# A change to a kernel

A Trainium2 kernel in raw Bass. Each change is traced through the code before it is run; then its result is given, and at the end why.

## The inputs

From the reference program:

~~~python
kernel_name = 'mk_perceiver_d2_seqx_r2_dd84e4'
~~~

The reference program's inputs, by name, type and shape:

~~~text
x: float32 [1, 512, 512]
ctx_1024: float32 [1, 8192, 512]
pos_BxS2: int32 [1, 8192]
mask_Bx1xSxS2_ik1: int32 [1, 1, 512, 8192]
L0_xattn_Wv: float32 [32, 32]
L0_xattn_Wk: float32 [32, 32]
L0_xattn_Wq: float32 [32, 32]
L0_xattn_Wo: float32 [512, 512]
L0_xattn_bo: float32 [512]
L0_attn_in_proj_w: float32 [512, 2048]
L0_attn_conv_w: float32 [1024, 4]
L0_attn_conv_b: float32 [1024]
L0_attn_x_proj_w: float32 [1024, 64]
L0_attn_dt_proj_w: float32 [32, 1024]
L0_attn_dt_proj_b: float32 [1024]
L0_attn_A_log: float32 [1024, 16]
L0_attn_D: float32 [1024]
L0_attn_out_proj_w: float32 [1024, 512]
L0_attn_ln_g: float32 [512]
L0_attn_ln_b: float32 [512]
L0_ffn_gate_w: float32 [8, 512]
L0_ffn_gate_bias: float32 [8]
L0_ffn_Wu: float32 [8, 2048, 512]
L0_ffn_bu: float32 [8, 2048]
L0_ffn_Wd: float32 [8, 512, 2048]
L0_ffn_bd: float32 [8, 512]
L0_ffn_sWu: float32 [2048, 512]
L0_ffn_sbu: float32 [2048]
L0_ffn_sWd: float32 [512, 2048]
L0_ffn_sbd: float32 [512]
L1_xattn_Wq: float32 [512, 512]
L1_xattn_Wk: float32 [512, 512]
L1_xattn_Wv: float32 [512, 512]
L1_xattn_Wo: float32 [512, 512]
L1_xattn_bo: float32 [512]
L1_attn_slope_rate: float32 [8, 1, 1]
L1_attn_qkvu_w: float32 [2048, 512]
L1_attn_qkvu_b: float32 [2048]
L1_attn_out_w: float32 [512, 512]
L1_attn_out_b: float32 [512]
L1_attn_theta: float32 [8, 1, 64]
L1_ffn_w_qkv: float32 [512, 1536]
L1_ffn_w_o: float32 [512, 512]
L1_ffn_g1: float32 [512]
L1_ffn_b1: float32 [512]
L1_ffn_wg: float32 [512, 8]
L1_ffn_w1: float32 [8, 512, 2048]
L1_ffn_bb1: float32 [8, 2048]
L1_ffn_w2: float32 [8, 2048, 512]
L1_ffn_bb2: float32 [8, 512]
L1_ffn_g2: float32 [512]
L1_ffn_b2: float32 [512]
~~~

## The kernel

This version passes the check below. Parts that the changes do not touch are left out, as marked.

~~~python
from contextlib import ExitStack
import concourse.bass as bass
from concourse import mybir
F32 = mybir.dt.float32
F32R = mybir.dt.float32r
BF16 = mybir.dt.bfloat16
F8 = mybir.dt.float8e4
I32 = mybir.dt.int32
ALU = mybir.AluOpType
ACT = mybir.ActivationFunctionType
AXIS_X = mybir.AxisListType.X
P = 128
T = 512
# ... lines 14 to 38 left out
class Kernel:
# ... lines 40 to 43 left out
        self.ctx = ctx
# ... lines 45 to 54 left out
    def sbuf(self, ctx, name, shape, dt):
        self.ntmp += 1
        return ctx.enter_context(self.nc.sbuf_tensor(f"{name}_{self.ntmp}", shape, dt))
    def sem(self, name, keep=False):
        self.ntmp += 1
        s = self.nc.alloc_semaphore(name=f"{name}_{self.ntmp}")
        if not keep:
            self.live.append(s)
        return s
# ... lines 64 to 303 left out
                    e.wait_ge(s_raw[b], 16 * (s // 2 + 1))
                    if s >= 2:
                        e.wait_ge(s_vmm, VT * (s - 1))
                        e.wait_ge(s_k0[b], 32 * (s // 2))
                    e.tensor_copy(cx[b][0][:], raw[b][:]).then_inc(s_cxhi, 1)
                    e.wait_ge(s_cxhi, s + 1)
                    e.tensor_tensor(cx[b][1][:], raw[b][:], cx[b][0][:].bitcast(F32), ALU.subtract).then_inc(s_cxlo, 1)
                for n, part in enumerate((wk, wv)):
                    e.wait_ge(s_whi, n + 1)
                    e.tensor_tensor(part[1][:], w_in[n][:].bitcast(F32), part[0][:].bitcast(F32), ALU.subtract
                                    ).then_inc(s_wlo, 1)
                    if n == 0:
                        split(0)
                for s in range(STEPS):
                    b = s % 2
                    if s + 1 < STEPS:
                        split(s + 1)
                    e.wait_ge(s_m[b], 16 * (s // 2 + 1))
                    e.tensor_scalar(mask_k[:, s * VT:(s + 1) * VT, :], m_raw[b], 0, -1.0, ALU.is_equal, ALU.mult,
                                    saturate=False).then_inc(s_mask, 1)
                    for m in range(DT):
                        e.wait_ge(s_khi, DT * s + m + 1)
                        e.tensor_tensor(kst[b][1][:, m, :], k.bank(m), kst[b][0][:, m, :].bitcast(F32), ALU.subtract
                                        ).then_inc(s_klo, 1)
                    if s == 1:
                        norm.dve_variance(e, k.x)
                        norm.dve_rows(e, xn, k.x)
                    if s == 2:
                        e.wait_ge(s_m4, 1)
                        e.wait_ge(s_clear, 1)
                        for g in range(4):
                            rows = slice(DH * g, DH * (g + 1))
                            e.tensor_copy(m4[rows, rows], k.bank(7)[rows, rows]).then_inc(s_m4c, 1)
                        norm.dve_turned(e, k.xnT)
        k.block_over()
PAIRS = KT // 2
WAVES = KT // 4
OUT_STEP, OUT_BACK = 18, 42
ROWS_STEP, ROWS_BACK = PAIRS - 3, KT
RECS = 8
REC_STEPS = range(OUT_STEP + 2, OUT_STEP + 2 + RECS)
def wave_step(w):
    return 2 * w + 2
def waves_done(g):
    h, p = divmod(g, PAIRS)
    return WAVES * h + p // 2 + 1
class Banks:
    def __init__(self, banks, first, sums):
        self.bank, self.user_before = {}, {}
        self.free_at, self.used = dict.fromkeys(banks, 0), {n: -3 + j for j, n in enumerate(banks)}
        self.user = dict.fromkeys(banks)
        self._take(("rows", 0), 0, 0, first)
        for b in range(H * KT):
            h, t = divmod(b, KT)
            waves = sums.pe_waves(h)
            if t == 2 * OUT_STEP + 2 and h > 0:
                self._take(("out", h - 1), b, KT * h + OUT_BACK)
            if waves and t == 2 * wave_step(waves[0]) + 2:
                self._take(("sums", h), b, KT * h + 2 * wave_step(waves[-1]) + 6 if h + 1 < H else KT * H + 1)
            if t == 2 * ROWS_STEP + 2 and h + 1 < H:
                self._take(("rows", h + 1), b, KT * h + ROWS_BACK)
            self._take(("block", b), b, 0)
        self._take(("out", H - 1), H * KT, 0)
    def _take(self, user, b, back, n=None):
        if n is None:
            n = min((n for n in self.user if self.free_at[n] <= b), key=lambda n: self.used[n])
        self.bank[user], self.user_before[user] = n, self.user[n]
        self.user[n], self.free_at[n], self.used[n] = user, back, b
class Sums:
    def __init__(self, by_dve, waves, by_dma, last_waves, last_by_dma):
        self.by_dve, self.waves, self.last_waves = by_dve, waves, last_waves
        self.dma_tiles, self.last_dma_tiles = by_dma, last_by_dma
        self.dve_adds = max(0, len(by_dve) - 1)
        self.first_two = 0 if by_dve else 1
        self.pool_adds = len(self.by_pool(0)) - self.first_two
    def pe_waves(self, h):
        return self.waves if h + 1 < H else self.last_waves
    def by_dma(self, h):
        return self.dma_tiles if h + 1 < H else self.last_dma_tiles
    def by_pool(self, h):
# ... lines 384 to 391 stand in the diff
        return self.pool_adds * h + max(1, self.by_pool(h).index(p) + 1 - self.first_two)
class KeptRows:
    def __init__(self, k, ctx, bias, rows):
        self.k, self.bias, self.rows = k, bias, rows
        self.row = k.sbuf(ctx, "out_bias", [P, D], F32)
        self.s_row, self.s_sum, self.s_kept = k.sem("s_out_bias"), k.sem("s_x_biased"), k.sem("s_x_kept")
    def sp_load(self, e):
        e.dma_start(self.row[:], self.bias.partition_broadcast(P)).then_inc(self.s_row, 16)
    def pool(self, e, norm):
        e.wait_ge(self.s_row, 16)
        e.wait_ge(norm.s_rows, TT)
        for i in range(TT):
            e.tensor_tensor(self.k.x[:, i, :], self.k.x[:, i, :], self.row[:], ALU.add).then_inc(self.s_sum, 1)
    def sp_store(self, e):
        e.wait_ge(self.s_sum, TT)
        e.dma_start(self.rows, self.k.x[:]).then_inc(self.s_kept, 16)
    def sp_end(self, e):
        e.wait_ge(self.s_kept, 16)
class Queries:
    def __init__(self, k, ctx):
        self.k = k
        self.dram = [k.dram(f"q_{n}_{k.ntmp}", [D, T]) for n in ("hi", "lo")]
        self.part = [k.sbuf(ctx, f"q_{n}", [P, DT, T], F32R) for n in ("hi", "lo")]
        self.s_mm, self.s_hi, self.s_lo = k.sem("s_q_mm"), k.sem("s_q_hi"), k.sem("s_q_lo")
        self.s_out = k.sem("s_q_stored")
    def pe(self, e, terms):
        for c in range(DT):
            matmuls(e, self.k.bank(2 + c), terms(c)).then_inc(self.s_mm, 1)
    def act(self, e):
        for c in range(DT):
            e.wait_ge(self.s_mm, c + 1)
            e.activation(self.part[0][:, c, :], self.k.bank(2 + c), ACT.Copy).then_inc(self.s_hi, 1)
    def dve(self, e):
        for c in range(DT):
            e.wait_ge(self.s_hi, c + 1)
            e.tensor_tensor(self.part[1][:, c, :], self.k.bank(2 + c), self.part[0][:, c, :].bitcast(F32), ALU.subtract
                            ).then_inc(self.s_lo, 1)
    def sp(self, e):
        for n, done in enumerate((self.s_hi, self.s_lo)):
            e.wait_ge(done, DT)
            e.dma_start(self.dram[n].rearrange("(c p) t -> p c t", p=P), self.part[n][:].bitcast(F32)
                        ).then_inc(self.s_out, 16)
        e.wait_ge(self.s_out, 32)
def cross_attention(k, ctx, q_hi_lo, k_hi_lo, v_heads, wo, w_out, x_rows, comb, scale, masks, attT):
    nc = k.nc
    masked = masks is not None
    rows_m = slice(QROWS, QROWS + 2)
    n_q, n_p = 3, 7 if masked else 16
    kring = 22 if masked else 36
# ... lines 441 to 447 stand in the diff
    v_buf = [k.x[:, j, :] for j in range(4)]
    prob = [k.sbuf(ctx, "prob", [P, 2, T], F32)[:] for _ in range(n_p - 2)] + [k.xnT[:, 0:2, :], k.xnT[:, 2:4, :]]
# ... lines 450 to 456 stand in the diff
    o_sb = k.sbuf(ctx, "o_sb", [P, T], F32)
    s_k = [k.sem("s_k") for _ in range(kring)]
    s_v = [k.sem("s_v") for _ in range(4)]
    s_q = [k.sem("s_q") for _ in range(n_q)]
    s_wo, s_xback = k.sem("s_wo"), k.sem("s_x_back")
    s_sign, s_ring = k.sem("s_lo_sign"), k.sem("s_ring_init")
    s_max, s_red = k.sem("s_max_mm"), k.sem("s_max_reduced")
    s_top, s_topT, s_mhi, s_mlo = k.sem("s_top"), k.sem("s_top_turned"), k.sem("s_m_hi"), k.sem("s_m_lo")
# ... lines 465 to 471 stand in the diff
    s_div, s_sumw, s_pesum, s_dhalf = k.sem("s_divided"), k.sem("s_sum_wave"), k.sem("s_pe_sum"), k.sem("s_den_sum_half")
    s_proj, s_xadd = k.sem("s_proj"), k.sem("s_x_added")
    vbank = k.bank(6)
    LAST_SUM = PAIRS - 1 - LEAD
    def chunk_cols(c):
        return slice(c * KC, (c + 1) * KC)
    def bank_of(kind, n):
        return k.bank(banks.bank[kind, n])
    def pe_sums(h):
        return h + 1 if sums.waves else int(h + 1 == H)
    def wait_for_bank(e, kind, n):
        if banks.user_before[kind, n] is None:
            return
        kind, n = banks.user_before[kind, n]
        if kind == "block":
            e.wait_ge(s_exp, n + 1)
        elif kind == "out":
            e.wait_ge(s_dsum, n + 1)
        elif kind == "sums":
            e.wait_ge(s_pesum, pe_sums(n))
        else:
            e.wait_ge(s_mlo, n + 1)
    def max_banks(q):
        return k.psum[:, 2 + 2 * (q % 2):4 + 2 * (q % 2), :].rearrange("p b n -> p (b n)")
    def turned_banks(q):
        return (0, 1) if q % 2 == 0 else (6, 7)
    with nc.Block() as block:
        @block.sync
        def _(e):
            def load_q(h):
                rows = slice(h * DH, (h + 1) * DH)
                if h >= n_q:
                    e.wait_ge(s_score, KT * (h - n_q + 1))
                for g, part in enumerate((0, 1, 0)):
                    e.dma_start(q_stack[h % n_q][g * DH:(g + 1) * DH, :].bitcast(F32), q_hi_lo[part][rows, :]
                                ).then_inc(s_q[h % n_q], 16)
            def load_k(n):
                h, c = divmod(n, NKC)
                rows = slice(h * DH, (h + 1) * DH)
                if n >= kring:
                    e.wait_ge(s_score, 4 * (n - kring) + 4)
                for g, part in enumerate((0, 0, 1)):
                    e.dma_start(k_ring[g * DH:(g + 1) * DH, n % kring, :].bitcast(F32),
                                k_hi_lo[part][rows, chunk_cols(c)]).then_inc(s_k[n % kring], 16)
            def load_v(m):
                if m >= 4:
                    e.wait_ge(s_wave, WAVES * (m - 4) // 4 + WAVES // 4)
                e.dma_start(v_buf[m % 4], v_heads[m // 4][:, m % 4 * T:(m % 4 + 1) * T]).then_inc(s_v[m % 4], 16)
            load_q(0)
            for n in range(kring):
                load_k(n)
            load_q(1)
            for m in range(4):
                load_v(m)
            for n in range(NCH):
                h, c = divmod(n, NKC)
                if n + kring < NCH:
                    load_k(n + kring)
                if c == 1 and h + 2 < H:
                    load_q(h + 2)
                if c % 4 == 1 and 4 <= 4 * h + c // 4 + 3 < 4 * H:
                    load_v(4 * h + c // 4 + 3)
                if c == 3 and h == H - 1:
                    if masked:
                        e.wait_ge(s_red, H * PAIRS)
                    e.dma_start(wo, w_out).then_inc(s_wo, 16)
            e.wait_ge(s_wave, WAVES * H)
            e.dma_start(k.x[:], x_rows).then_inc(s_xback, 16)
            k.clear_old(e)
        @block.tensor
        def _(e):
            def maxima(q):
                h, r = divmod(q, PAIRS)
                c2, i = divmod(r, TT)
                n = NKC * h + 2 * c2
                if r == 0:
                    e.wait_ge(s_q[h % n_q], 48 * (h // n_q + 1))
                if i == 0:
                    e.wait_ge(s_k[n % kring], 48 * (n // kring + 1))
                    e.wait_ge(s_k[(n + 1) % kring], 48 * ((n + 1) // kring + 1))
# ... lines 552 to 573 left out
            def scores(b):
# ... lines 575 to 578 left out
                if b == 0:
                    e.wait_ge(s_ring, kring)
                    if masked:
                        e.wait_ge(s_maskq, PAIRS)
                out = bank_of("block", b)
                if masked and b % 4 == 2:
# ... lines 585 to 587 left out
                if masked and b % 4 != 2:
                    e.matmul(out, k.ident_big[:], masks[1][:, t, :], start=True, stop=False)
                e.matmul(out, k_ring[:, n % kring, kt * P:(kt + 1) * P], q_stack[h % n_q][:],
                         start=not masked, stop=True, skip_group_check=masked and b % 4 == 2).then_inc(s_score, 1)
            def wave(h, w):
# ... lines 593 to 602 left out
                ins.then_inc(s_wave, 1)
                if w in sums.pe_waves(h):
                    sum_wave(h, w)
            def sum_wave(h, w):
                first, last = sums.pe_waves(h)[0], sums.pe_waves(h)[-1]
                if w == first:
                    wait_for_bank(e, "sums", h)
                for n in range(4):
                    t = 4 * w + n
                    ins = e.matmul(bank_of("sums", h)[n * DH:(n + 1) * DH, :], k.ones[:, 0:DH],
                                   prob[(PAIRS * h + t // 2) % n_p][:, t % 2, :], start=w == first, stop=w == last,
                                   skip_group_check=True)
                ins.then_inc(s_sumw, 1)
            def head_out(h):
                out = bank_of("out", h)
                e.wait_ge(s_osb, h + 1)
                wait_for_bank(e, "out", h)
                e.wait_ge(s_merge, 16 * (h + 1))
                if sums.pe_waves(h):
                    e.wait_ge(s_pesum, pe_sums(h))
                    e.matmul(out[3 * DH:4 * DH, :], k.ones[:, 0:DH], den_pe, start=True, stop=True)
                e.matmul(out[0:DH, :], comb, o_sb[:], start=True, stop=True)
                e.matmul(out[DH:2 * DH, :], k.ones[:, 0:DH], den_pool[h % 2][:, 0, :], start=True, stop=True)
                e.matmul(out[2 * DH:3 * DH, :], k.ones[:, 0:DH], den_pool[h % 2][:, 1, :], start=True, stop=True
                         ).then_inc(s_head, 1)
            def waves_after(h, p):
                for w in range(WAVES):
                    if h > 0 and wave_step(w) == p + PAIRS:
                        wave(h - 1, w)
                    elif h < H and wave_step(w) == p:
                        wave(h, w)
            if masked:
                turn_mask(0)
                turn_mask(1)
            for q in range(PAIRS + LEAD):
                if q == PAIRS + 1:
                    max_rows(0)
                maxima(q)
                if masked and q + 2 < PAIRS:
                    turn_mask(q + 2)
            for g in range(H * PAIRS):
                h, p = divmod(g, PAIRS)
                scores(2 * g)
                if g + PAIRS + LEAD < H * PAIRS:
                    maxima(g + PAIRS + LEAD)
                scores(2 * g + 1)
                waves_after(h, p)
                if p == ROWS_STEP and h + 1 < H:
                    max_rows(h + 1)
                if p == OUT_STEP and h > 0:
                    head_out(h - 1)
            waves_after(H, 0)
            e.wait_ge(s_wo, 16)
            e.wait_ge(s_exp, H * KT)
            e.wait_ge(s_red, H * PAIRS)
            e.wait_ge(s_div, DT - 1)
            def project(i):
                matmuls(e, k.bank(2 + i), [(attT[:, c, i * P:(i + 1) * P], wo[:, c, :]) for c in range(DT - 1)],
                        stop=False)
            project(0)
            project(1)
            head_out(H - 1)
            project(2)
            project(3)
            for i in range(TT):
                e.wait_ge(s_div, DT + i)
                e.matmul(k.bank(2 + i), attT[:, DT - 1, i * P:(i + 1) * P], wo[:, DT - 1, :], start=False, stop=True
                         ).then_inc(s_proj, 1)
        @block.scalar
        def _(e):
            def m_hi_rows(h):
                e.wait_ge(s_topT, h + 1)
                e.activation(q_stack[h % n_q][rows_m, :], bank_of("rows", h)[rows_m, :], ACT.Copy).then_inc(s_mhi, 1)
            def tile_free(g):
                if g < n_p:
                    return
                e.wait_ge(s_wave, waves_done(g - n_p))
                h, p = divmod(g - n_p, PAIRS)
                if p // 2 in sums.pe_waves(h):
                    e.wait_ge(s_sumw, sums.pe_done(h, p // 2))
# ... lines 683 to 689 stand in the diff
                e.wait_ge(s_score, b + 1)
                if b % 2 == 0:
                    tile_free(b // 2)
                e.activation(prob[b // 2 % n_p][:, b % 2, :], bank_of("block", b), ACT.Exp, scale=scale
                             ).then_inc(s_exp, 1)
            def mask_first(b):
                wait_for_bank(e, "block", b)
                e.activation(bank_of("block", b), masks[1][:, b % KT, :], ACT.Copy, scale=BIG).then_inc(s_pre, 1)
            def take_values(h):
                e.wait_ge(s_wave, WAVES * (h + 1))
                if h > 0:
                    e.wait_ge(s_head, h)
                e.activation(o_sb[:], vbank, ACT.Copy).then_inc(s_osb, 1)
            def take_sums(h):
                if h > 0:
                    e.wait_ge(s_head, h)
                e.wait_ge(s_sumw, sums.pe_done(h, sums.pe_waves(h)[-1]))
                e.activation(den_pe, bank_of("sums", h), ACT.Copy, scale=1.0 / DH).then_inc(s_pesum, 1)
            def head_rows(h):
                g = slice(DH * (h % 4), DH * (h % 4) + DH)
                e.wait_ge(s_head, h + 1)
                out = bank_of("out", h)
                e.activation(attT[g, h // 4, :], out[0:DH, :], ACT.Copy).then_inc(s_att, 1)
                if h % 4 == 0 and h > 0:
                    e.wait_ge(s_div, h // 4)
                e.activation(den4[g, :], out[DH:2 * DH, :], ACT.Copy).then_inc(s_att, 1)
            if masked:
                for q in range(PAIRS):
                    c2, i = divmod(q, TT)
                    a = turned_banks(q)[0]
                    e.wait_ge(s_maskT, q + 1)
                    e.activation(masks[0][:, i, 2 * c2 * KC:2 * (c2 + 1) * KC],
                                 k.psum[:, a:a + 2, :].rearrange("p b n -> p (b n)"), ACT.Copy).then_inc(s_maskq, 1)
            m_hi_rows(0)
            for g in range(H * PAIRS):
                h, p = divmod(g, PAIRS)
                exponentials(2 * g)
                if masked and g % 2 == 0:
                    mask_first(2 * g + 2)
                if p == wave_step(WAVES - 1) - PAIRS + 1 and h > 0:
                    take_values(h - 1)
                if p == PAIRS - 2 and h + 1 < H:
                    m_hi_rows(h + 1)
                exponentials(2 * g + 1)
                if p == OUT_STEP and h > 0:
                    head_rows(h - 1)
                if h + 1 < H and sums.waves and p == wave_step(sums.waves[-1]):
                    take_sums(h)
            take_values(H - 1)
            take_sums(H - 1)
            head_rows(H - 1)
        @block.vector
        def _(e):
            def maxima(q):
                h, r = divmod(q, PAIRS)
                c2, i = divmod(r, TT)
                out = row_max[:, i, c2:c2 + 1]
                e.wait_ge(s_max, q + 1)
                if r == 0 and h > 0:
                    e.wait_ge(s_top, 2 * h)
                if not masked:
                    e.reduce_max(out, max_banks(q), AXIS_X).then_inc(s_red, 1)
                    return
                if h == 0:
                    e.wait_ge(s_maskq, q + 1)
                e.tensor_tensor_reduce(out=max_banks(q), in0=max_banks(q),
                                       in1=masks[0][:, i, 2 * c2 * KC:2 * (c2 + 1) * KC], scale=1.0,
                                       scalar=-3.0e38, op0=ALU.add, op1=ALU.max, accum_out=out).then_inc(s_red, 1)
            def top_of_rows(h):
                e.wait_ge(s_red, PAIRS * (h + 1))
                if h > 0:
                    e.wait_ge(s_topT, h)
                for n in range(2):
                    e.tensor_reduce(top2[:, :, n:n + 1], row_max[:], AXIS_X, ALU.max).then_inc(s_top, 1)
            def m_lo_rows(h):
                e.wait_ge(s_mhi, h + 1)
                m_rows = q_stack[h % n_q][rows_m, :]
                e.scalar_tensor_tensor(out=m_rows, in0=m_rows.bitcast(F32), scalar=lo_sign[rows_m, :],
                                       in1=bank_of("rows", h)[rows_m, :], op0=ALU.mult, op1=ALU.add).then_inc(s_mlo, 1)
            def add_tile(h, j):
                p = sums.by_dve[j + 1]
                den, tile = den_pool[h % 2], prob[(PAIRS * h + p) % n_p]
                e.wait_ge(s_exp, 2 * (PAIRS * h + p) + 2)
                if j == 0:
                    if h >= 2:
                        e.wait_ge(s_head, h - 1)
                    e.tensor_tensor(den[:], prob[PAIRS * h % n_p], tile, ALU.add).then_inc(s_ddve, 1)
                else:
                    e.wait_ge(s_ddve, sums.dve_adds * h + j)
                    e.tensor_tensor(den[:], den[:], tile, ALU.add).then_inc(s_ddve, 1)
            def den_sum(h):
                g = slice(DH * (h % 4), DH * (h % 4) + DH)
                e.wait_ge(s_att, 2 * h + 2)
                out = bank_of("out", h)
                if sums.pe_waves(h):
                    e.tensor_tensor(den4[g, :], den4[g, :], out[3 * DH:4 * DH, :], ALU.add).then_inc(s_dhalf, 1)
                    e.wait_ge(s_dhalf, pe_sums(h))
                e.tensor_tensor(den4[g, :], den4[g, :], out[2 * DH:3 * DH, :], ALU.add).then_inc(s_dsum, 1)
            def reciprocal(g, cols):
                e.wait_ge(s_dsum, 4 * (g + 1))
                e.reciprocal(den4[:, cols], den4[:, cols]).then_inc(s_rec, 1)
            e.wait_ge(s_sign, 2)
            for q in range(PAIRS + LEAD):
                if q == PAIRS + 1:
                    m_lo_rows(0)
                maxima(q)
                if q == PAIRS - 1:
                    top_of_rows(0)
            for g in range(H * PAIRS):
                h, p = divmod(g, PAIRS)
                if g + PAIRS + LEAD < H * PAIRS:
                    maxima(g + PAIRS + LEAD)
                if p == LAST_SUM and h + 1 < H:
                    top_of_rows(h + 1)
                if p == PAIRS - 2 and h + 1 < H:
                    m_lo_rows(h + 1)
                if 3 <= p < 3 + sums.dve_adds:
                    add_tile(h, p - 3)
                if p == OUT_STEP + 1 and h > 0:
                    den_sum(h - 1)
                if h % 4 == 0 and h > 0 and p in REC_STEPS:
                    n = REC_STEPS.index(p)
                    reciprocal(h // 4 - 1, slice(n * T // RECS, (n + 1) * T // RECS))
            den_sum(H - 1)
            for i in range(TT):
                cols = slice(i * P, (i + 1) * P)
                reciprocal(H // 4 - 1, cols)
                e.wait_ge(s_rec, RECS * (H // 4 - 1) + i + 1)
                e.tensor_tensor(attT[:, DT - 1, cols], attT[:, DT - 1, cols], den4[:, cols], ALU.mult).then_inc(s_div, 1)
            e.wait_ge(s_xback, 16)
            for i in range(TT):
                e.wait_ge(s_proj, i + 1)
                e.tensor_tensor(k.x[:, i, :], k.x[:, i, :], k.bank(2 + i), ALU.add).then_inc(s_xadd, 1)
        @block.gpsimd
        def _(e):
            e.memset(lo_sign[rows_m, :], -1.0).then_inc(s_sign, 1)
            e.wait_ge(s_sign, 1)
            e.memset(lo_sign[QROWS:QROWS + 1, :], 0.0).then_inc(s_sign, 1)
            for n in range(kring):
                e.memset(k_ring[rows_m, n, :].bitcast(F32), -1.0).then_inc(s_ring, 1)
# ... lines 830 to 846 stand in the diff
                if p == tiles[1] and not sums.by_dve:
                    if h >= 2:
                        e.wait_ge(s_head, h - 1)
                    e.tensor_tensor(den[:], prob[(PAIRS * h + tiles[0]) % n_p], tile, ALU.add).then_inc(s_dpool, 1)
                    return
                if p == tiles[0]:
                    e.wait_ge(s_ddve, sums.dve_adds * (h + 1))
                else:
                    e.wait_ge(s_dpool, sums.pool_done(h, p) - 1)
                e.tensor_tensor(den[:], den[:], tile, ALU.add).then_inc(s_dpool, 1)
            def divide(g):
                e.wait_ge(s_rec, RECS * (g + 1))
                e.tensor_tensor(attT[:, g, :], attT[:, g, :], den4[:], ALU.mult).then_inc(s_div, 1)
# ... lines 860 to 866 stand in the diff
                    if p in sums.by_dma(h):
                        e.wait_ge(s_exp, 2 * (PAIRS * h + p) + 2)
                        add_by_dma(h, p, tile)
                    elif p in sums.by_pool(h)[sums.first_two:]:
                        add_by_pool(h, p, tile)
            merge(H - 1)
    k.block_over()
def l0_cross(k):
    x_rows = k.dram("x0_kept", [P, TT, D])
    with ExitStack() as outer:
        attT = k.sbuf(outer, "attT", [P, DT, T], F32)
        with ExitStack() as ctx:
            mask_k = k.sbuf(ctx, "mask_k", [P, KT, T], F8)
            comb = k.sbuf(ctx, "comb", [P, DH], F32)
            with ExitStack() as tmp:
                spare = k.sbuf(tmp, "spare", [P, DT, D], F32)
                m4 = k.sbuf(tmp, "m4", [P, P], F32)
                wq = k.sbuf(tmp, "wq", [DH, DH], F32)
                wk = k.sbuf(tmp, "wk", [DH, DH], F32)
                prepare_context(k, mask_k, spare, m4, comb, wq, wk, attT, x_rows)
                q = Queries(k, tmp)
                with k.nc.Block() as block:
                    @block.sync
                    def _(e):
                        q.sp(e)
                        k.clear_old(e)
                    @block.tensor
                    def _(e):
                        q.pe(e, lambda c: [(m4[:], k.xnT[:, c, :])])
                    @block.scalar
                    def _(e):
                        q.act(e)
                    @block.vector
                    def _(e):
                        q.dve(e)
                k.block_over()
            mask_q = k.sbuf(ctx, "mask_q", [P, TT, S2], BF16)
            wo = mask_q[:, 0, 0:2 * DT * D].bitcast(F32).rearrange("p (c n) -> p c n", c=DT)
            cross_attention(k, ctx, q.dram, k.k0, k.i["ctx_heads"], wo,
                            k.i["L0_xattn_WoT"].rearrange("(k p) n -> p k n", p=P),
                            x_rows, comb[:], D ** -0.5, (mask_q, mask_k), attT)
def l1_cross(k):
    x_rows = k.dram("x_kept", [P, TT, D])
    with ExitStack() as outer:
        attT = k.sbuf(outer, "attT", [P, DT, T], F32)
        wo = k.sbuf(outer, "w_out", [P, DT, D], F32)
        with ExitStack() as ctx:
            comb = k.sbuf(ctx, "comb", [P, DH], F32)
            with ExitStack() as tmp:
                wq3 = k.sbuf(tmp, "wq3", [P, DT, H, QROWS], F32)
                wq = k.sbuf(tmp, "wq", [P, DT, D], F32)
                xn = k.sbuf(tmp, "xn", [P, TT, D], F32)
                norm = Norm(k, tmp)
                q = Queries(k, tmp)
                s_wq3, s_wq = k.sem("s_wq3"), k.sem("s_wq")
                kept = KeptRows(k, tmp, k.i["L1_xattn_bo"], x_rows)
                with k.nc.Block() as block:
                    @block.sync
                    def _(e):
                        e.dma_start(wq3[:], k.i["L1_xattn_WqT3"].rearrange("(k p) (h n) -> p k h n", p=P, n=QROWS)
                                    ).then_inc(s_wq3, 16)
                        kept.sp_load(e)
                        kept.sp_store(e)
                        q.sp(e)
                        kept.sp_end(e)
                        k.clear_old(e)
                    @block.gpsimd
                    def _(e):
                        kept.pool(e, norm)
                    @block.vector
                    def _(e):
                        for g in range(4):
                            rows = slice(g * DH, (g + 1) * DH)
                            e.tensor_copy(comb[rows, :], k.ident[rows, rows])
                        norm.dve_variance(e, k.x)
                        norm.dve_rows(e, xn, k.x)
                        norm.dve_turned(e, k.xnT)
                        q.dve(e)
                    @block.scalar
                    def _(e):
# ... lines 947 to 1093 left out
def scan_states(k, u, zs, w, s_half):
# ... lines 1095 to 1104 left out
    with ExitStack() as tmp:
# ... lines 1106 to 1121 left out
        def h(n):
            return db_of(n) if n in by_pool else k.bank(n_da + by_dve.index(n) % n_h)
# ... lines 1124 to 1129 left out
        def c_done(n):
            return (s_cp, by_pool.index(n) + 1) if n in by_pool else (s_cd, by_dve.index(n) + 1)
        with nc.Block() as block:
# ... lines 1133 to 1204 left out
            def _(e):
# ... lines 1206 to 1224 left out
                for n in range(last):
# ... lines 1226 to 1228 left out
                    if n in by_dve and by_dve.index(n) >= n_h:
                        e.wait_ge(s_cd, by_dve.index(n) - n_h + 1)
# ... lines 1231 to 1258 left out
def l0_scan(k):
    nc = k.nc
    out_w = k.i["L0_attn_out_proj_w"].rearrange("(k p) n -> p k n", p=P)
    s_half = k.sem("s_out_half", keep=True)
# ... lines 1263 to 1316 left out
        self.k, self.to, self.w_gate, self.bias_row, self.softmax = k, routes, w_gate, bias_row, softmax
        self.s = k.sbuf(tmp, "scores", [P, TT, E], F32)
        self.before = k.sbuf(tmp, "before", [P, E, E], F32)
# ... lines 1320 to 1537 left out
def sparse_experts(k, ctx, rows, route, bias, up_w, down_w, func, acc, pick, spare):
# ... lines 1539 to 1558 left out
    s_y, s_stored = k.sem("s_y"), [k.sem("s_y_stored", keep=True) for _ in range(2)]
    s_back, s_acc = [k.sem("s_y_back", keep=True) for _ in range(2 * TT)], k.sem("s_acc")
# ... lines 1561 to 1894 left out
        to = Routes(k, outer)
# ... lines 1896 to 2469 left out
def causal_to_routes(k, hh, gain2, x_part, to):
    nc, i = k.nc, k.i
    with ExitStack() as outer:
# ... lines 2473 to 2479 left out
        s_wo, s_small = k.sem("s_ffn_wo", keep=True), k.sem("s_ffn_small", keep=True)
# ... lines 2481 to 2549 left out
        to = Routes(k, outer)
# ... lines 2551 to 2594 left out
    ctx = a["ctx_1024"][0]
# ... lines 2596 to 2643 left out
~~~

## The check

Each version is built for the chip and then run in the instruction-level simulator with its race detector on. The run must end, and the outputs must be finite and agree with the reference within bounds. A version can fail by a data race, a semaphore race, a deadlock, NaN or inf, wrong values, a read of memory that it has not written, or a refusal by the build. The simulator fills memory that was never written with NaN and refuses most reads of bytes that still belong to an earlier tile. The race detector takes semaphore waits and drains, with what follows from them, as order. Queue order serves between TensorE's matmuls and transposes, except in the row-tile case below; on another engine it does not order a compute instruction's write after an earlier compute instruction's read, whatever the distance. It also counts as data races, when nothing orders them, two engines on one PSUM bank and 32-partition quadrant, reads included; two matmuls from different row tiles of one tiling mode into one bank and quadrant; and two Pool instructions in which different Q7 cores both read or both write the same 16 partitions, the cores being counted from each operand's start partition. A wait on an engine's compute instruction covers its earlier compute instructions. Most reads of SBUF or PSUM bytes last written under another tensor's name are refused, padding included.

## Change 1, to the kernel above

~~~diff
--- before.py
+++ after.py
@@ -384,8 +384,8 @@
         return [p for p in range(PAIRS) if p not in self.by_dve and p not in self.by_dma(h) and p // 2 not in self.pe_waves(h)]
     def pe_done(self, h, w):
         return len(self.waves) * h + self.pe_waves(h).index(w) + 1
-    def dma_done(self, h, p):
-        return len(self.dma_tiles) * h + self.by_dma(h).index(p) + 1
+    def dma_done(self, h, p, n_dma):
+        return len(self.dma_tiles) * (h // n_dma) + self.by_dma(h).index(p) + 1
     def dve_done(self, h, p):
         return self.dve_adds * h + max(1, self.by_dve.index(p))
     def pool_done(self, h, p):
@@ -441,7 +441,7 @@
     if masked:
         sums = Sums([0, 1, 2, 3, 4], [], list(range(5, PAIRS - 2, 3)), [12, 13, 14, 15], [5, 8, 11, 14, 17, 20, 23])
     else:
-        sums = Sums([], [9, 10, 11], [2, 5, 8, 11, 14, 16, 24, 27, 29], [9, 10, 11, 12, 13, 14, 15], [2, 5, 8, 11, 14, 16])
+        sums = Sums([], [9, 10, 11], [2, 5, 8, 11, 14, 17, 24, 27, 30], [9, 10, 11, 12, 13, 14, 15], [2, 5, 8, 11, 14, 17])
     banks = Banks((0, 1, 7), 7, sums)
     q_stack = [k.sbuf(ctx, "q_stack", [QROWS + 2, T], F32R) for _ in range(n_q)]
     k_ring = k.sbuf(ctx, "k_ring", [QROWS + 2, kring, KC], F32R)
@@ -450,7 +450,8 @@
     row_max = k.sbuf(ctx, "row_max", [P, TT, NKC // 2], F32)
     top2 = k.sbuf(ctx, "row_top2", [P, TT, 2], F32)
     den_pool = [k.sbuf(ctx, "den_pool", [P, 2, T], F32) for _ in range(2)]
-    den_dma = k.sbuf(ctx, "den_dma", [P, 2, T], F32)
+    n_dma, merge_step = (1, 1) if masked else (2, 3)
+    den_dma = [k.sbuf(ctx, "den_dma", [P, 2, T], F32) for _ in range(n_dma)]
     den_pe = prob[(PAIRS * (H - 1) + 24) % n_p][:, 0, :] if not sums.waves else k.sbuf(ctx, "den_pe", [P, T], F32)[:]
     den4 = k.sbuf(ctx, "den_of_4_heads", [P, T], F32)
     lo_sign = k.sbuf(ctx, "lo_sign", [QROWS + 2, 1], F32)
@@ -465,7 +466,7 @@
     s_score, s_exp, s_wave = k.sem("s_score"), k.sem("s_exp"), k.sem("s_wave")
     s_pre = k.sem("s_mask_first")
     s_ddve, s_dpool, s_dsum = k.sem("s_den_dve"), k.sem("s_den_pool"), k.sem("s_den_sum")
-    s_ddma = k.sem("s_den_dma", keep=True)
+    s_ddma = [k.sem("s_den_dma", keep=True) for _ in range(n_dma)]
     s_merge = k.sem("s_den_merged", keep=True)
     s_osb, s_head, s_att, s_rec = k.sem("s_o_sb"), k.sem("s_head_out"), k.sem("s_att"), k.sem("s_den_rec")
     s_maskT, s_maskq = k.sem("s_mask_turned"), k.sem("s_mask_q_done")
@@ -683,7 +684,7 @@
                 elif p in sums.by_dve:
                     e.wait_ge(s_ddve, sums.dve_done(h, p))
                 elif p in sums.by_dma(h):
-                    e.wait_ge(s_ddma, 16 * sums.dma_done(h, p))
+                    e.wait_ge(s_ddma[h % n_dma], 16 * sums.dma_done(h, p, n_dma))
                 else:
                     e.wait_ge(s_dpool, sums.pool_done(h, p))
             def exponentials(b):
@@ -830,17 +831,17 @@
             e.wait_ge(s_ring, kring)
             def merge(h):
                 e.wait_ge(s_dpool, sums.pool_done(h, sums.by_pool(h)[-1]))
-                e.wait_ge(s_ddma, 16 * sums.dma_done(h, sums.by_dma(h)[-1]))
-                e.dma_start(den_pool[h % 2][:], den_dma[:], accum_op=ALU.add).then_inc(s_merge, 16)
+                e.wait_ge(s_ddma[h % n_dma], 16 * sums.dma_done(h, sums.by_dma(h)[-1], n_dma))
+                e.dma_start(den_pool[h % 2][:], den_dma[h % n_dma][:], accum_op=ALU.add).then_inc(s_merge, 16)
             def add_by_dma(h, p, tile):
                 m = sums.by_dma(h).index(p)
                 if m > 0:
-                    e.wait_ge(s_ddma, 16 * (sums.dma_done(h, p) - 1))
-                    e.dma_start(den_dma[:], tile, accum_op=ALU.add).then_inc(s_ddma, 16)
+                    e.wait_ge(s_ddma[h % n_dma], 16 * (sums.dma_done(h, p, n_dma) - 1))
+                    e.dma_start(den_dma[h % n_dma][:], tile, accum_op=ALU.add).then_inc(s_ddma[h % n_dma], 16)
                 else:
-                    if h > 0:
-                        e.wait_ge(s_merge, 16 * h)
-                    e.dma_start(den_dma[:], tile).then_inc(s_ddma, 16)
+                    if h >= n_dma:
+                        e.wait_ge(s_merge, 16 * (h + 1 - n_dma))
+                    e.dma_start(den_dma[h % n_dma][:], tile).then_inc(s_ddma[h % n_dma], 16)
             def add_by_pool(h, p, tile):
                 den, tiles = den_pool[h % 2], sums.by_pool(h)
                 e.wait_ge(s_exp, 2 * (PAIRS * h + p) + 2)
@@ -860,7 +861,7 @@
             for h in range(H):
                 for p in range(PAIRS):
                     tile = prob[(PAIRS * h + p) % n_p]
-                    if p == 1 and h > 0:
+                    if p == merge_step and h > 0:
                         merge(h - 1)
                     if p == PAIRS - 2 and h % 4 == 0 and h > 0:
                         divide(h // 4 - 1)
~~~

### Trace

1. The diff, hunk by hunk.
   - `Sums.dma_done` gains `n_dma` and multiplies by `h // n_dma`.
   - The unmasked `Sums` tables change: 16 becomes 17 and 29 becomes 30 in the DMA tiles, and 16 becomes 17 in the last head's list.
   - `den_dma` becomes a list of `n_dma` buffers. The pair `(n_dma, merge_step)` is (1, 1) masked and (2, 3) unmasked.
   - `s_ddma` becomes a list of `n_dma` kept semaphores.
   - `tile_free` on the scalar engine indexes that list.
   - `merge` and `add_by_dma` on gpsimd index buffer and semaphore by `h % n_dma`. The `s_merge` wait before a head's first copy becomes `16 * (h + 1 - n_dma)` for `h >= n_dma`.
   - The merge of head h-1 moves from `p == 1` to `p == merge_step`.

2. Sizes. Four row tiles, tile indices up to 30 and waves up to 15 fit KT = 64, PAIRS = 32, WAVES = 16. With DT = 4 and four heads per attT slice, H = 16. The last head is then h = 15.

3. Tables. Waves 9, 10, 11 cover pairs 18 to 23. The DMA tiles are 2, 5, 8, 11, 14, 17, 24, 27, 30, nine as before. The pool keeps 17 pairs: 0, 1, 3, 4, 6, 7, 9, 10, 12, 13, 15, 16, 25, 26, 28, 29, 31. `first_two` = 1, so `pool_adds` = 16, unchanged. In head 15 the waves cover 18 to 31, the DMA takes six tiles and the pool twelve, ending at 16. Every pair has exactly one owner. Closed.

4. `dma_done` counts. Is the base right on each semaphore?
   - Unmasked, head 0 puts 1 to 9 on semaphore 0, head 1 puts 1 to 9 on semaphore 1, and head 2 gives 9 * 1 + 1 = 10 on semaphore 0.
   - Head 15: 9 * 7 + 1 = 64 on semaphore 1. Heads 1, 3, ..., 13 are seven heads with nine tiles each, 63 increments. It agrees.
   - Masked, `h // 1` = h gives the old value.
   - The parity in `tile_free` comes from `divmod(g - n_p, PAIRS)`, the tile's own head, so it picks the right semaphore.

5. Can two DMAs on one `s_ddma` be in flight together? For m > 0, `e.wait_ge(s_ddma[h % n_dma], 16 * (sums.dma_done(h, p, n_dma) - 1))` precedes the start. For m = 0 in head h, the previous user of that semaphore is head h-2's last tile. `merge(h - 2)`, issued in head h-1 at p = 3, waited for it on the same engine. No two overlap on one semaphore.

6. Reuse of `den_dma`. Head 2, p = 2 overwrites buffer 0 after `s_merge >= 16 * 1`, which is merge(0), the DMA that reads buffer 0. Head 9 waits for 16 * 8, merges 0 to 7, and merge(7) reads buffer 1. Head 15 waits for 16 * 14, merges 0 to 13, and merge(13) reads buffer 1. Heads 0 and 1 meet fresh buffers, and their first DMA is a plain copy, so nothing unwritten is read. The buffer bytes are protected, provided that each `s_merge` value really means those merges.

7. Does each `s_merge` value mean that? All merges share one semaphore.
   - Head 1: p = 2 copies without an `s_merge` wait, and p = 3 issues merge(0).
   - Head 2: p = 2 waits for 16, then p = 3 issues merge(1). merge(0) has landed.
   - Head 9: p = 2 waits for 128, then p = 3 issues merge(8). Merges 0 to 7 have landed.
   - Head 15: p = 2 waits for 224, then p = 3 issues merge(14). Merges 0 to 13 have landed.
   - After the loop, `merge(H - 1)` issues merge(15). The guard for merge(14) would be the p = 2 wait of a head 16, which does not exist.
   
   In the old code head 15 issued merge(14) at p = 1, then waited for `16 * h` = 240 at p = 2, so merge(14) had landed long before merge(15).

8. Does another wait order merge(14) before merge(15)? On gpsimd after p = 3 of head 15:
   - the pool adds wait for `s_exp` and `s_dpool`;
   - the DMA adds wait for `s_exp` and `s_ddma[1]`;
   - `divide` needs `h % 4 == 0`, false for 15;
   - `merge(15)` waits for `s_dpool` at tile 16 and `s_ddma[1]` at tile 17.
   
   None of these counts a merge. Both merges are gpsimd DMAs, but the Trainium skill's DMA page says that two DMAs on the same queue are not ordered in completion, and that two in flight on one semaphore can fill each other's count.

9. Does the order come through the tensor engine? The consumer is `e.wait_ge(s_merge, 16 * (h + 1))` in `head_out(14)`, value 240, run at h = 15, p = OUT_STEP = 18, after the scores of g = 498. merge(15) needs tile 17 of head 15, `s_exp >= 2 * 497 + 2 = 996`, so the exponential of b = 995, so the score of b = 995, issued by PE at g = 497, one trip before `head_out(14)`. Bank `("out", 14)` is taken at t = 38, later than t = 35 of block 995, so no bank wait reaches it. The prob ring of 16 waits on waves and sums, never on `s_merge`. The pool's `s_head` wait at head 15, p = 1 is for 14, which is `head_out(13)`. No path leads from the 240 wait to the issue of merge(15).

10. Consequence. At the wait for 240 the semaphore can hold 224 plus a mix of increments from merge(14) and merge(15). PE may then read `den_pool[0]` while merge(14) is still adding to it. In likely timing merge(14) ended some fourteen pairs earlier, but the detector does not take timing as order. The root is a wait that different increments can meet, and the unordered read of `den_pool[0]` follows from it.

11. The masked variant: `n_dma` = 1. Head 15 waits for 16 * 15 at p = 5, after merge(14) at p = 1. No gap. The fault is in the unmasked call; the line of that call is left out, but the `else` tables and `l1_cross` show the use.

12. `den_pool` and stalls. merge(h-1) writes `den_pool[(h-1) % 2]` while head h's adds write the other. The next writer of the merged buffer is head h+1, p = 1, after `s_head >= h`, whose `head_out(h-1)` waited for the merge. PE needs merge(h-1) at p = 18, and the pool issues it at p = 3 from tiles already made. No cycle.

13. Space. One more [P, 2, T] F32 buffer costs 4096 bytes per partition, only in the unmasked case. The persistent tensors are in left-out lines, so the total cannot be formed. The accumulate stays on gpsimd with fp32 SBUF operands, the form the DMA page allows.

14. Weighing. Tables, counts, buffer reuse and liveness close. The finding left is `s_merge` at the last head: merge(14) and merge(15) are unordered, and PE's wait for 240 lies between them. It follows on every schedule from the missing order. The forecast is a semaphore race report, with the data race on `den_pool[0]` as its secondary form and lack of space as a smaller risk.

Verdict before the run: it fails with a semaphore race (chance of passing: 9 in 100).

### Result

The version passed the check. It also gave the right result on a Trainium2 chip.

## Why change 1 passed

A near version failed with a semaphore race:

~~~text
SemaphoreRace: Pool (I-36088) waits for semaphore $107 s_den_dma_544 >= 144, which can be met by Pool (I-36078) (incremented it to 144) and also by Pool (I-36085) (incremented it to 160): on hardware the wait may pass after either.
~~~

From that version to this one:

~~~diff
--- before.py
+++ after.py
@@ -385,6 +385,6 @@
     def pe_done(self, h, w):
         return len(self.waves) * h + self.pe_waves(h).index(w) + 1
-    def dma_done(self, h, p):
-        return len(self.dma_tiles) * h + self.by_dma(h).index(p) + 1
+    def dma_done(self, h, p, n_dma):
+        return len(self.dma_tiles) * (h // n_dma) + self.by_dma(h).index(p) + 1
     def dve_done(self, h, p):
         return self.dve_adds * h + max(1, self.by_dve.index(p))
@@ -467,5 +467,5 @@
     s_pre = k.sem("s_mask_first")
     s_ddve, s_dpool, s_dsum = k.sem("s_den_dve"), k.sem("s_den_pool"), k.sem("s_den_sum")
-    s_ddma = k.sem("s_den_dma", keep=True)
+    s_ddma = [k.sem("s_den_dma", keep=True) for _ in range(n_dma)]
     s_merge = k.sem("s_den_merged", keep=True)
     s_osb, s_head, s_att, s_rec = k.sem("s_o_sb"), k.sem("s_head_out"), k.sem("s_att"), k.sem("s_den_rec")
@@ -685,5 +685,5 @@
                     e.wait_ge(s_ddve, sums.dve_done(h, p))
                 elif p in sums.by_dma(h):
-                    e.wait_ge(s_ddma, 16 * sums.dma_done(h, p))
+                    e.wait_ge(s_ddma[h % n_dma], 16 * sums.dma_done(h, p, n_dma))
                 else:
                     e.wait_ge(s_dpool, sums.pool_done(h, p))
@@ -832,15 +832,15 @@
             def merge(h):
                 e.wait_ge(s_dpool, sums.pool_done(h, sums.by_pool(h)[-1]))
-                e.wait_ge(s_ddma, 16 * sums.dma_done(h, sums.by_dma(h)[-1]))
+                e.wait_ge(s_ddma[h % n_dma], 16 * sums.dma_done(h, sums.by_dma(h)[-1], n_dma))
                 e.dma_start(den_pool[h % 2][:], den_dma[h % n_dma][:], accum_op=ALU.add).then_inc(s_merge, 16)
             def add_by_dma(h, p, tile):
                 m = sums.by_dma(h).index(p)
                 if m > 0:
-                    e.wait_ge(s_ddma, 16 * (sums.dma_done(h, p) - 1))
-                    e.dma_start(den_dma[h % n_dma][:], tile, accum_op=ALU.add).then_inc(s_ddma, 16)
+                    e.wait_ge(s_ddma[h % n_dma], 16 * (sums.dma_done(h, p, n_dma) - 1))
+                    e.dma_start(den_dma[h % n_dma][:], tile, accum_op=ALU.add).then_inc(s_ddma[h % n_dma], 16)
                 else:
                     if h >= n_dma:
                         e.wait_ge(s_merge, 16 * (h + 1 - n_dma))
-                    e.dma_start(den_dma[h % n_dma][:], tile).then_inc(s_ddma, 16)
+                    e.dma_start(den_dma[h % n_dma][:], tile).then_inc(s_ddma[h % n_dma], 16)
             def add_by_pool(h, p, tile):
                 den, tiles = den_pool[h % 2], sums.by_pool(h)
~~~

The easiest place to break is `merge(h - 1)` at `merge_step` 3: head h's tile 2 has already started its plain copy, and nothing makes that copy wait for the previous head's last add. In the near version both incremented one `s_ddma`. Head 0's nine DMA tiles bring it to 144 and head 1's first copy to 160. `merge(0)` waits for 144, so the message's pair is likely tile 30 of head 0 (I-36078) and tile 2 of head 1 (I-36085).

`s_ddma[h % n_dma]` puts these on two semaphores, and `h // n_dma` counts only that parity's heads. On each semaphore the next increment starts only after the last was waited for. Head 2's first copy follows `merge(0)`, which waited for 144. The bytes are kept by `16 * (h + 1 - n_dma)`.

`s_merge` stays single. In head 15, tile 5's DMA is issued after `merge(14)`. Tile 8 waits for `16 * (66 - 1)` = 1040, tile 5's full count, before `merge(15)`. The Trainium skill's DMA page says that SWDGE posts from all 16 engines and that each increment lands after every earlier write of its engine. So `merge(14)` has landed. The page's rule likely plays the same part in the detector.

The trace in hindsight. Step 8 went wrong in what it drew from "None of these counts a merge." The sentence is true, but the step looked only for a wait on `s_merge` and assumed that a wait on a later DMA's semaphore says nothing of an earlier DMA. It cited the rule that data writes are not ordered, and left out that the semaphore increment is a strongly ordered write. The printed `e.wait_ge(s_ddma[h % n_dma], 16 * (sums.dma_done(h, p, n_dma) - 1))` runs for tiles 8, 11, 14 and 17 of head 15, each time for a DMA issued after `merge(14)`. That closes the question.

Steps 10 and 14 fall with it, and so does step 11's "The fault is in the unmasked call": the 240 wait cannot be filled by `merge(15)`, which is issued only after `merge(14)` has brought 240. Step 9's finding, that no path leads from the 240 wait to `merge(15)`, is right but not needed. Steps 4, 5 and 6 recount correctly and do close the `s_ddma` risk that the near version met. The data race on `den_pool[0]` named in step 10 is not in the passing version.

To carry over. When a DMA completion moves past the next DMA on a shared semaphore, check whether its wait can be filled by both; before calling two gpsimd DMAs unordered, look for a full-count wait on a gpsimd DMA issued after the first and before the second.
